# Grouped-query attention, layer norm, quantised feed-forward and second layer norm

A Trainium2 kernel in raw Bass, and a series of changes to it. Each change is traced through the code, then its result is given.

Each batch runs as a segment of 64 units: the tensor engine forms scores twice, once for row maxima and once transposed for `exp`, with the negated maxima stacked as extra contraction rows of `q_stack`. ScalarE writes `probs`, Pool sums its key slices into `prob_sum`, the tensor engine forms values in `o_bank` and sums in `z_bank`, and VectorE normalises. While one batch is in attention, the tail of the previous one runs: output projection, layer norm, rounding to integers, a transpose, the feed-forward matmul, rescaling and a second layer norm. Weights for the feed-forward are quantised during the first segment. Every engine has its own program, and counting semaphores such as `exp_done`, `z_done` and `round_done` order them.

## The inputs

The reference program's inputs, by name, type and shape:

~~~text
L0_attn_x: float32 [8, 512, 512]
L0_attn_Wq: float32 [512, 512]
L0_attn_Wk: float32 [512, 128]
L0_attn_Wv: float32 [512, 128]
L0_attn_Wo: float32 [512, 512]
L0_ffn_weight: float32 [512, 512]
L0_ffn_bias: float32 [512]
~~~

## The kernel

This version passes the check below. Parts that the changes do not touch are left out, as marked.

~~~python
from contextlib import ExitStack
import concourse.bass as bass
from concourse import mybir
F32 = mybir.dt.float32
F32R = mybir.dt.float32r
BF16 = mybir.dt.bfloat16
F16 = mybir.dt.float16
ALU = mybir.AluOpType
ACT = mybir.ActivationFunctionType
AX_X = mybir.AxisListType.X
P = 128
HEAD = 32
NKV = 4
LN_EPS = 1e-5
QMAX = 127.0
QMIN = -128.0
FREE = 1
ROUND = 12582912.0
HALF_BITS = 0x4200
HALF_AT, HALF_STEP = 3.0, 512.0
K, Q0, V, VT, Q1, Q2, Q3 = 4, 5, 6, 7, 8, 9, 10
FRONT = 11
SPLIT_AT = {0: 0, 1: 1, 2: 2, 3: 3, K: 4, Q0: 5, Q1: 6, Q2: 7, Q3: 8}
SPLITS = 9
Q_JOB = (Q0, Q1, Q2, Q3)
LEAD = 24
FIRST_LEAD = 16
FIRST_Q2_AFTER = (1, 5, 7, 9)
PV_AT = 1
MIDDLE = dict(
# ... lines 31 to 62 left out
FIRST = dict(
# ... lines 64 to 76 left out
LAST = dict(
# ... lines 78 to 108 left out
def plan_of(front, tail):
    return MIDDLE if front and tail else FIRST if front else LAST
WO_HI_ACT = (6, 8, 10, 13)
WO_LO_DVE = (9, 11, 12, 14)
PREPARE_DVE = 15
SPREAD_SCALES = 23
WEIGHT_T_PE = (26, 34, 42, 47)
LAST_HI_ACT = (37, 44, 60)
LAST_LO_DVE = (39, 47, 61)
LAST_WO_PE = (47, 57, 58)
LAST_STEPS = dict(res1=0, rstd1=0, norm1=4, bias=5, maxx=6, round=7, xqt=8, xq=9, ffn=10, rescale=12, res2=14,
                  rstd2=15, norm2=15)
LAST_TILE = 2
LAST_TAIL = [(step, t) for _, t, step in sorted((at + t * LAST_TILE, t, step) for t in range(4) for step, at in LAST_STEPS.items())]
def attention_ffn_kernel(nc, x, wq, wk, wv, wo, w_ffn, bias_ffn, out):
    B, S, D = x.shape
    KC = D // P
    QT = S // P
    GROUPS = D // (NKV * HEAD)
    STEPS = GROUPS * QT
    UNITS = STEPS * NKV
    SCALE = float(HEAD) ** -0.5
    STACK = 3 * HEAD
    STACK_M = STACK + 2
    STACKED = 16 * 3 * NKV
    ADDS = NKV * (QT - 1)
    PASSES = 3 * KC
    assert (D, S, GROUPS, QT, KC) == (512, 512, 4, 4, 4) and B % 2 == 0
    with ExitStack() as ctx:
        def sb(name, shape, dt=F32):
            return ctx.enter_context(nc.sbuf_tensor(name, shape, dt))
        def bank(name, n=1):
            return ctx.enter_context(nc.psum_tensor(name, [P, n, 512], F32))
        def sem(name):
            return ctx.enter_context(nc.semaphore(name))
        ident = sb("ident", [P, P])
        ident_half = sb("ident_half", [P, P], F16)
        ones = sb("ones", [P, P])
        wq_hi, wq_lo = (sb(f"wq_{h}", [P, KC, GROUPS, P], F32R) for h in ("hi", "lo"))
        wkv_hi, wkv_lo = (sb(f"wkv_{h}", [P, KC, 2, P], F32R) for h in ("hi", "lo"))
        wo_hi, wo_lo = (sb(f"wo_{h}", [P, GROUPS, D], F32R) for h in ("hi", "lo"))
        w_int = sb("w_int", [P, KC, D], BF16)
        w_scale = sb("w_scale", [P, D])
        bias = sb("bias", [P, D])
        x_tok = sb("x_tok", [P, QT, D])
        x_hi, x_lo = (sb(f"x_{h}", [P, KC, S], F32R) for h in ("hi", "lo"))
        q_parts = sb("q_parts", [P, 2, S])
        k_parts = sb("k_parts", [P, 2, S])
        q_stack = sb("q_stack", [P, GROUPS, NKV, S], F32R)
        k_stack = sb("k_stack", [P, 2, NKV, S], F32R)
        v_tok = sb("v_tok", [P, 2, QT, P])
        row_max = sb("row_max", [P, 2, NKV * QT])
        neg_max = sb("neg_max", [NKV * QT, 2, P])
        probs = sb("probs", [P, QT, NKV, S])
        prob_sum = sb("prob_sum", [P, NKV, S])
        inv_sum = sb("inv_sum", [P, S])
        one_ish = sb("one_ish", [P, S])
        o_norm = sb("o_norm", [P, 2, GROUPS, S])
        o_hi, o_lo = (sb(f"o_{h}", [P, GROUPS, P], F32R) for h in ("hi", "lo"))
        stats = sb("stats", [P, QT, 6])
        mv1, mv2 = sb("mv1", [P, QT, 2]), sb("mv2", [P, QT, 2])
        rs1, rs2 = sb("rs1", [P, QT, 4]), sb("rs2", [P, QT, 4])
        small = sb("small", [P, 3])
        stack_mark = sb("stack_mark", [P, 3])
        freed_mark = sb("freed_mark", [P, 6])
        x_scale = sb("x_scale", [P, QT, 3])
        w_stat = x_scale[:].rearrange("p t n -> p (t n)").rearrange("p (n c) -> p n c", c=KC)
        s_bank, st_bank = bank("s_bank", 2), bank("st_bank", 2)
        o_bank, z_bank, front_bank, tail_bank = (bank(n)[:, 0, :] for n in ("o_bank", "z_bank", "front_bank", "tail_bank"))
        y_sb, xn_sb, z_sb, u_sb = (sb(n, [P, D]) for n in ("y_sb", "xn_sb", "z_sb", "u_sb"))
        xq_sb = sb("xq_sb", [P, KC, P], BF16)
        one_set = dict(y=y_sb[:], xn=xn_sb[:], z=z_sb[:], u=u_sb[:], xq=xq_sb[:], bank=tail_bank)
        last_sets = [dict(y=x_tok[:, t, :], xn=probs[:, 0, t, :], z=probs[:, 1, t, :], u=probs[:, 2, t, :],
                          xq=probs[:, 3, t, 0:D // 2].bitcast(BF16).rearrange("p (c t) -> p c t", c=KC),
                          bank=(front_bank, s_bank[:, 0, :], s_bank[:, 1, :], tail_bank)[t]) for t in range(QT)]
        first_bank = {0: front_bank, 1: tail_bank, 2: s_bank[:, 0, :], 3: s_bank[:, 1, :], K: st_bank[:, 0, :],
# ... lines 185 to 196 left out
        q_stacked = [sem(f"q_stacked{i}") for i in range(GROUPS)]
        k_stacked = sem("k_stacked")
        first_k_stacked = [sem(f"first_k_stacked{j}") for j in range(NKV)]
        first_q_stacked = [sem(f"first_q_stacked{j}") for j in range(NKV)]
        first_q2_stacked = sem("first_q2_stacked")
        s_done, max_done = sem("s_done"), sem("max_done")
        mt_done, mh_done, ml_done = sem("mt_done"), sem("mh_done"), sem("ml_done")
        m_stacked = [sem(f"m_stacked{i}") for i in range(GROUPS)]
        st_done, exp_done, pv_done, o_read = sem("st_done"), sem("exp_done"), sem("pv_done"), sem("o_read")
        sum_done, z_done, ln_done, inv_done = sem("sum_done"), sem("z_done"), sem("ln_done"), sem("inv_done")
        correct_done, scaled_done, norm_done = sem("correct_done"), sem("scaled_done"), sem("norm_done")
        o_hi_done, o_lo_done, wo_done = sem("o_hi_done"), sem("o_lo_done"), sem("wo_done")
        last_hi_done, last_lo_done = sem("last_hi_done"), sem("last_lo_done")
        x_res_in, y_done, mv1_done, mv2_done = (sem(n) for n in ("x_res_in", "y_done", "mv1_done", "mv2_done"))
        rs1_done, rs2_done = sem("rs1_done"), sem("rs2_done")
        xn_done, xmax_done, xsc_done, xinv_done = sem("xn_done"), sem("xmax_done"), sem("xsc_done"), sem("xinv_done")
        xb_done, round_done, xqt_done, xqt_read = sem("xb_done"), sem("round_done"), sem("xqt_done"), sem("xqt_read")
        ffn_done, u_done, z2_done = (sem(n) for n in ("ffn_done", "u_done", "z2_done"))
        out_done, out_stored = sem("out_done"), sem("out_stored")
        def wait(eng, s, value):
            if not (isinstance(value, int) and value <= 0):
                eng.wait_ge(s, value)
        def leads_of(b, p, u):
            if isinstance(b, int) and b == 0 and u < LEAD - FIRST_LEAD:
                places = (FIRST_LEAD + 2 * u, FIRST_LEAD + 2 * u + 1)
            elif is_last(b) and u + LEAD >= UNITS:
                places = ()
            else:
                places = (u + LEAD,)
            for place in places:
                over, n = divmod(place, UNITS)
                yield b + over, (p + over) % 2, n // (QT * NKV), n // QT % NKV, n % QT
        def before(b, p, i):
            return (b, p, i - 1) if i else (b - 1, 1 - p, GROUPS - 1)
        def buffers(b, t):
            return last_sets[t] if isinstance(b, int) and b == B - 1 else one_set
        def is_last(b):
            return isinstance(b, int) and b == B - 1
        def stack_heads(eng, heads, dst, parts, done):
            for j in heads:
                for r, part in enumerate(parts):
                    eng.dma_start(dst[r * HEAD:(r + 1) * HEAD, j, :].bitcast(F32),
                                  part[j * HEAD:(j + 1) * HEAD, :]).then_inc(done, 16)
        def first_stack_k(eng, j):
            eng.wait_ge(front_lo, SPLIT_AT[K] + 1)
            hi, lo = k_parts[:, 0, :], k_parts[:, 1, :]
            stack_heads(eng, (j,), k_stack[:, 0, :, :], (hi, lo, hi), first_k_stacked[j])
        def first_stack_q(eng, j):
            eng.wait_ge(front_lo, SPLIT_AT[Q0] + 1)
            hi, lo = q_parts[:, 0, :], q_parts[:, 1, :]
            stack_heads(eng, (j,), q_stack[:, 0, :, :], (hi, hi, lo), first_q_stacked[j])
        block = ctx.enter_context(nc.Block())
        @block.tensor
        def _(pe):
            def share(part, parts):
                return range(PASSES * part // parts, PASSES * (part + 1) // parts)
            def passes(dst, a_hi, a_lo, b_hi, b_lo, numbers):
                for n in numbers:
                    c, m = divmod(n, 3)
                    left, right = ((a_hi, b_hi), (a_hi, b_lo), (a_lo, b_hi))[m]
                    last = nc.tensor.matmul(dst, left(c), right(c), start=(n == 0), stop=(n == PASSES - 1))
                return last
# ... lines 259 to 276 left out
            def front_in_turn(b, f, part, parts):
                if part == 0:
                    if f in (VT, Q1):
                        wait(pe, front_hi, b * FRONT + f)
                    else:
                        wait(pe, front_lo, b * SPLITS + (SPLIT_AT[Q0] + 1 if f == V else SPLIT_AT[f]))
                    if isinstance(b, int) and b == 0:
                        pe.wait_ge(wq_lo_done, GROUPS)
                front_job(b, f, front_bank, k_parts, share(part, parts) if f >= K and f != VT else range(PASSES))
            def scores(b, p, i, j, qt):
                if qt == 0 and isinstance(b, int) and b == 0 and i == 0:
                    pe.wait_ge(first_k_stacked[j], STACKED // NKV)
                    pe.wait_ge(first_q_stacked[j], STACKED // NKV)
                elif qt == 0:
                    pe.wait_ge(q_stacked[i], (b + 1) * STACKED)
                    if i == 0 and j == 0:
                        pe.wait_ge(k_stacked, (b + 1) * STACKED)
                wait(pe, max_done, b * UNITS + (i * NKV + j) * QT + qt - 1)
                nc.tensor.matmul(s_bank[:, qt % 2, :], q_stack[0:STACK, i, j, qt * P:(qt + 1) * P],
                                 k_stack[0:STACK, p, j, :], start=True, stop=True).then_inc(s_done, 1)
            def scores_t(b, p, u):
                i, kt, j = u // (QT * NKV), u // NKV % QT, u % NKV
                if kt == 0 and j == 0:
                    pe.wait_ge(m_stacked[i], (b + 1) * 32)
                wait(pe, exp_done, b * UNITS + u - 1)
                nc.tensor.matmul(st_bank[:, j % 2, :], k_stack[0:STACK_M, p, j, kt * P:(kt + 1) * P],
                                 q_stack[0:STACK_M, i, j, :], start=True, stop=True).then_inc(st_done, 1)
            def pv(b, p, s):
# ... lines 305 to 309 left out
                if kt == 0:
                    wait(pe, o_read, b * GROUPS + i)
                pe.wait_ge(exp_done, b * UNITS + (s + 1) * NKV)
                for j in range(NKV):
                    rows = slice(j * HEAD, (j + 1) * HEAD)
                    last = nc.tensor.matmul(o_bank[rows, :], v_tok[:, p, kt, rows], probs[:, kt, j, :],
                                            start=(kt == 0), stop=(kt == QT - 1), skip_group_check=True)
                last.then_inc(pv_done, 1)
            def sums(b, i):
                pe.wait_ge(ml_done, b * GROUPS + i + 2 if not (is_last(b) and i == GROUPS - 1) else B * GROUPS)
                apart = is_last(b) and i == GROUPS - 1
                pe.wait_ge(sum_done, (b * GROUPS + i) * ADDS + ADDS - (2 * NKV if apart else 0))
                addends = (prob_sum[:], probs[:, QT - 2], probs[:, QT - 1]) if apart else (prob_sum[:],)
                for n, addend in enumerate(addends):
                    for j in range(NKV):
                        last = nc.tensor.matmul(z_bank[j * HEAD:(j + 1) * HEAD, :], ones[:, 0:HEAD], addend[:, j, :],
                                                start=(n == 0), stop=(n == len(addends) - 1), skip_group_check=True)
                last.then_inc(z_done, 1)
            def max_t(b, i):
                wait(pe, correct_done, b * GROUPS + i - 1)
                pe.wait_ge(max_done, b * UNITS + (i + 1) * QT * NKV)
                nc.tensor.transpose(z_bank[0:NKV * QT, 0:P], row_max[:, i % 2, :], ident[:]).then_inc(mt_done, 1)
            def out_proj(b, t, part, parts):
                if part == 0:
                    pe.wait_ge(o_hi_done, b * QT + t + 1)
                    pe.wait_ge(o_lo_done, b * QT + t + 1)
                    pe.wait_ge(u_done, FREE + b * QT + t)
                last = passes(tail_bank, lambda g: o_hi[:, g, :], lambda g: o_lo[:, g, :], lambda g: wo_hi[:, g, :],
                              lambda g: wo_lo[:, g, :], share(part, parts))
                if part == parts - 1:
                    last.then_inc(wo_done, 1)
            def last_out_proj(t, first, end):
                if first == 0:
                    if t == 0:
                        pe.wait_ge(front_lo, B * SPLITS)
                    elif t < QT - 1:
                        pe.wait_ge(max_done, B * UNITS)
                    else:
                        pe.wait_ge(u_done, FREE + (B - 1) * QT)
                pe.wait_ge(last_hi_done, end)
                pe.wait_ge(last_lo_done, end)
                part_of = lambda m: (lambda g: m[:, g, t * P:(t + 1) * P])
                last = passes(last_sets[t]["bank"], part_of(x_hi), part_of(x_lo), lambda g: wo_hi[:, g, :],
                              lambda g: wo_lo[:, g, :], range(3 * first, 3 * end))
                if end == GROUPS:
                    last.then_inc(wo_done, 1)
            def xq_transpose(b, t):
                w = buffers(b, t)
                pe.wait_ge(round_done, b * QT + t + 1)
                low = w["y"].bitcast(F16).rearrange("p (n h) -> p h n", h=2)[:, 0, :]
                for c in range(KC):
                    last = nc.tensor.transpose(w["bank"].bitcast(F16)[:, c * P:(c + 1) * P], low[:, c * P:(c + 1) * P],
                                               ident_half[:])
                last.then_inc(xqt_done, 1)
            def ffn(b, t):
                w = buffers(b, t)
                pe.wait_ge(xqt_read, b * QT + t + 1)
                for c in range(KC):
                    last = nc.tensor.matmul(w["bank"], w["xq"][:, c, :], w_int[:, c, :], start=(c == 0), stop=(c == KC - 1))
                last.then_inc(ffn_done, 1)
            def spread_scales():
                pe.wait_ge(ident_set, 3)
                pe.wait_ge(w_diag_done, KC)
                for o in range(KC):
                    last = nc.tensor.matmul(tail_bank[:, o * P:(o + 1) * P], ones[:], xn_sb[:, o * P:(o + 1) * P],
                                            start=True, stop=True)
                last.then_inc(w_bcast, 1)
            def weight_transpose(c):
                if c == 0:
                    pe.wait_ge(w_clipped, KC)
                pe.wait_ge(w_t_read, c + 1)
                for o in range(KC):
                    last = nc.tensor.transpose(tail_bank[:, o * P:(o + 1) * P], wf_raw[:, o, c * P:(c + 1) * P], ident[:])
                last.then_inc(w_t_done, 1)
            def segment(b, p, front, tail):
                plan = plan_of(front, tail)
                for u in range(UNITS):
# ... lines 387 to 417 left out
                    if not tail and u == SPREAD_SCALES:
                        spread_scales()
            pe.wait_ge(ident_set, 2)
            for f in range(K):
                front_job(0, f, first_bank[f], None)
# ... lines 423 to 457 left out
        def _(act):
            def front_part(b, p, f, source, parts):
                act.wait_ge(front_done, b * FRONT + f + 1)
                if f < K:
                    last = nc.scalar.copy(x_hi[:, :, f * P:(f + 1) * P], source.rearrange("p (c t) -> p c t", c=KC))
                elif f == V:
                    last = nc.scalar.copy(parts[:, 0, :], source)
                elif f == VT:
                    last = nc.scalar.copy(v_tok[:, p, :, :], source.rearrange("p (t d) -> p t d", t=QT))
                else:
                    last = nc.scalar.copy(parts[:, 0, :].bitcast(F32R), source)
                last.then_inc(front_hi, 1)
            def front_in_turn(b, p, f):
                if f in Q_JOB:
                    n = Q_JOB.index(f)
                    wait(act, q_stacked[n - 1], (b + (n > 0)) * STACKED)
                if f == K:
                    wait(act, k_stacked, b * STACKED)
                if f == V:
                    act.wait_ge(k_stacked, (b + 1) * STACKED)
                front_part(b, p, f, front_bank, k_parts if f in (K, V) else q_parts)
            def first_front(f):
                front_part(0, 0, f, first_bank[f], first_parts.get(f, k_parts if f == K else q_parts))
            def wkv_part(n):
                act.wait_ge(wkv_in[n], 16)
                nc.scalar.copy(wkv_hi[:, :, n, :], wkv_raw[:, :, n * P:(n + 1) * P]).then_inc(wkv_hi_done, 1)
            def wq_part(i):
                act.wait_ge(wq_in, 16)
                nc.scalar.copy(wq_hi[:, :, i, :].rearrange("p c (j d) -> p c j d", j=NKV),
                               wq_raw.rearrange("p c (j i d) -> p i c j d", j=NKV, i=GROUPS)[:, i]).then_inc(wq_hi_done, 1)
            def last_split_hi(i):
                act.wait_ge(norm_done, (B - 1) * GROUPS + i + 1)
                act.wait_ge(front_done, B * FRONT)
                nc.scalar.copy(x_hi[:, i, :], o_norm[:, 1, i, :]).then_inc(last_hi_done, 1)
            def exp(b, u):
                i, kt, j = u // (QT * NKV), u // NKV % QT, u % NKV
                if j == 0:
                    wait(act, pv_done, b * STEPS + u // NKV - 3)
                    wait(act, sum_done, (b * GROUPS + i - 1) * ADDS + (NKV, NKV, 2 * NKV, 3 * NKV)[kt])
                    if isinstance(b, int) and b == 0 and i == 0:
                        act.wait_ge(*((wq_lo_done, GROUPS), (wkv_lo_done, 2), (q_stacked[1], STACKED),
                                      (q_stacked[2], STACKED))[kt])
                act.wait_ge(st_done, b * UNITS + u + 1)
                nc.scalar.activation(probs[:, kt, j, :], st_bank[:, j % 2, :], ACT.Exp, scale=SCALE).then_inc(exp_done, 1)
            def o_evacuate(b, p, i):
                act.wait_ge(pv_done, b * STEPS + (i + 1) * QT)
                if isinstance(b, int) and b == 0 and i == 0:
                    act.wait_ge(wo_lo_done, GROUPS)
                if isinstance(b, int) and b == 1 and i == 0:
                    act.wait_ge(w_t_done, KC)
                nc.scalar.mul(o_norm[:, p, i, :], o_bank, -1.0).then_inc(o_read, 1)
            def inverse(b, i):
                wait(act, norm_done, b * GROUPS + i)
                act.wait_ge(z_done, b * GROUPS + i + 1)
                nc.scalar.activation(inv_sum[:], z_bank, ACT.Ln).then_inc(ln_done, 1)
                act.wait_ge(ln_done, b * GROUPS + i + 1)
                nc.scalar.activation(inv_sum[:], inv_sum[:], ACT.Exp, scale=-1.0).then_inc(inv_done, 1)
            def max_hi(b, i):
                wait(act, m_stacked[i - 1], (b + (i > 0)) * 32)
                act.wait_ge(mt_done, b * GROUPS + i + 1)
                nc.scalar.mul(neg_max[:, 0, :].bitcast(F32R), z_bank[0:NKV * QT, 0:P], -1.0).then_inc(mh_done, 1)
            def o_split_hi(b, p, t):
                act.wait_ge(norm_done, (b + 1) * GROUPS)
                act.wait_ge(wo_done, FREE + b * QT + t)
                nc.scalar.copy(o_hi[:], o_norm[:, p, :, t * P:(t + 1) * P]).then_inc(o_hi_done, 1)
            def normalize1(b, t):
                w = buffers(b, t)
                act.wait_ge(rs1_done, b * QT + t + 1)
                if not is_last(b):
                    act.wait_ge(xb_done, FREE + b * QT + t)
                nc.scalar.activation(w["xn"], w["y"], ACT.Identity, bias=rs1[:, t, 2:3], scale=rs1[:, t, 1:2]).then_inc(xn_done, 1)
            def round_x(b, t):
                w = buffers(b, t)
                act.wait_ge(xinv_done, b * QT + t + 1)
                nc.scalar.activation(w["y"], w["xn"], ACT.Copy, bias=ROUND + HALF_BITS,
                                     scale=x_scale[:, t, 2:3]).then_inc(round_done, 1)
            def xq_evacuate(b, t):
                w = buffers(b, t)
                act.wait_ge(xqt_done, FREE + b * QT + t + 1)
                nc.scalar.activation(w["xq"], w["bank"].bitcast(F16)[:, 0:D].rearrange("p (c t) -> p c t", c=KC), ACT.Copy,
                                     bias=-HALF_AT * HALF_STEP, scale=HALF_STEP).then_inc(xqt_read, 1)
            def normalize2(b, t):
                w = buffers(b, t)
                act.wait_ge(rs2_done, b * QT + t + 1)
                nc.scalar.activation(w["u"], w["z"], ACT.Identity, bias=rs2[:, t, 2:3], scale=rs2[:, t, 1:2]).then_inc(out_done, 1)
            def segment(b, p, front, tail):
                plan = plan_of(front, tail)
                for u in range(UNITS):
                    exp(b, u)
                    if u in plan["o_act"]:
# ... lines 548 to 562 left out
                    for t in range(QT):
# ... lines 564 to 573 left out
                        if not tail and u == WEIGHT_T_PE[t] + 1:
                            act.wait_ge(w_t_done, t + 1)
                            nc.scalar.activation(w_int[:, t, :], tail_bank, ACT.Copy, bias=-ROUND).then_inc(w_t_read, 1)
                        if not tail and u == WO_HI_ACT[t]:
                            act.wait_ge(wo_in, 16 * NKV)
# ... lines 579 to 620 left out
        def _(dve):
            def front_part(b, f, source, parts):
                dve.wait_ge(front_hi, b * FRONT + f + 1)
                if f < K:
                    t = slice(f * P, (f + 1) * P)
                    last = nc.vector.tensor_tensor(x_lo[:, :, t], source.rearrange("p (c t) -> p c t", c=KC),
                                                   x_hi[:, :, t].bitcast(F32), ALU.subtract)
                else:
                    last = nc.vector.tensor_tensor(parts[:, 1, :].bitcast(F32R), source, parts[:, 0, :], ALU.subtract)
                last.then_inc(front_lo, 1)
            def first_front(f):
                front_part(0, f, first_bank[f], first_parts.get(f, k_parts if f == K else q_parts))
            def wkv_part(n):
                dve.wait_ge(wkv_hi_done, n + 1)
                nc.vector.tensor_tensor(wkv_lo[:, :, n, :], wkv_raw[:, :, n * P:(n + 1) * P],
                                        wkv_hi[:, :, n, :].bitcast(F32), ALU.subtract).then_inc(wkv_lo_done, 1)
            def wq_part(i):
                dve.wait_ge(wq_hi_done, i + 1)
                nc.vector.tensor_tensor(wq_lo[:, :, i, :].rearrange("p c (j d) -> p c j d", j=NKV),
                                        wq_raw.rearrange("p c (j i d) -> p i c j d", j=NKV, i=GROUPS)[:, i],
                                        wq_hi[:, :, i, :].bitcast(F32).rearrange("p c (j d) -> p c j d", j=NKV),
                                        ALU.subtract).then_inc(wq_lo_done, 1)
            def last_split_lo(i):
                dve.wait_ge(last_hi_done, i + 1)
                nc.vector.tensor_tensor(x_lo[:, i, :], o_norm[:, 1, i, :], x_hi[:, i, :].bitcast(F32),
                                        ALU.subtract).then_inc(last_lo_done, 1)
            def row_maxima(b, p, i, j, qt):
                if j == 0 and qt == 0:
                    wait(dve, mt_done, b * GROUPS + i - 1)
                dve.wait_ge(s_done, b * UNITS + (i * NKV + j) * QT + qt + 1)
                nc.vector.tensor_reduce(row_max[:, i % 2, j * QT + qt:j * QT + qt + 1], s_bank[:, qt % 2, :],
                                        AX_X, ALU.max).then_inc(max_done, 1)
            def max_lo(b, i):
                dve.wait_ge(mh_done, b * GROUPS + i + 1)
                nc.vector.scalar_tensor_tensor(out=neg_max[:, 1, :].bitcast(F32R), in0=z_bank[0:NKV * QT, 0:P],
                                               scalar=-1.0, in1=neg_max[:, 0, :], op0=ALU.mult,
                                               op1=ALU.subtract).then_inc(ml_done, 1)
            def correct(b, i):
                dve.wait_ge(inv_done, b * GROUPS + i + 1)
                wait(dve, norm_done, b * GROUPS + i)
                nc.vector.tensor_tensor(one_ish[:], z_bank, inv_sum[:], ALU.mult).then_inc(correct_done, 1)
            def scale_o(b, p, i):
                dve.wait_ge(o_read, b * GROUPS + i + 1)
                dve.wait_ge(inv_done, b * GROUPS + i + 1)
                nc.vector.tensor_tensor(o_norm[:, p, i, :], o_norm[:, p, i, :], inv_sum[:], ALU.mult).then_inc(scaled_done, 1)
            def normalize(b, p, i):
                dve.wait_ge(scaled_done, b * GROUPS + i + 1)
                dve.wait_ge(correct_done, b * GROUPS + i + 1)
                nc.vector.scalar_tensor_tensor(out=o_norm[:, p, i, :], in0=one_ish[:], scalar=2.0, in1=o_norm[:, p, i, :],
                                               op0=ALU.subtract, op1=ALU.mult).then_inc(norm_done, 1)
            def o_split_lo(b, p, t):
                dve.wait_ge(o_hi_done, b * QT + t + 1)
                nc.vector.tensor_tensor(o_lo[:], o_norm[:, p, :, t * P:(t + 1) * P], o_hi[:].bitcast(F32),
                                        ALU.subtract).then_inc(o_lo_done, 1)
            def residual1(b, t):
                w, n = buffers(b, t), b * QT + t
                if is_last(b):
                    dve.wait_ge(x_tok_in[t], B * 16 + 16)
                else:
                    dve.wait_ge(x_res_in, n * 16 + 16)
                dve.wait_ge(wo_done, FREE + n + 1)
                nc.vector.tensor_tensor(w["y"], w["bank"], w["y"], ALU.add).then_inc(y_done, 1)
            def statistics(t, source, mv, done):
                nc.vector.bn_stats(stats[:, t, :], source)
                dve.drain()
                nc.vector.bn_aggr(mv[:, t, :], stats[:, t, :]).then_inc(done, 1)
            def statistics1(b, t):
                dve.wait_ge(y_done, b * QT + t + 1)
                statistics(t, buffers(b, t)["y"], mv1, mv1_done)
            def scale_of_x(b, t):
                n = b * QT + t
                dve.wait_ge(xn_done, n + 1)
                nc.vector.tensor_reduce(x_scale[:, t, 0:1], buffers(b, t)["xn"], AX_X, ALU.max,
                                        apply_absolute_value=True).then_inc(xmax_done, 1)
                dve.wait_ge(xmax_done, n + 1)
                nc.vector.tensor_scalar(x_scale[:, t, 1:2], x_scale[:, t, 0:1], 1.0 / QMAX, 1e-12, ALU.mult,
                                        ALU.max).then_inc(xsc_done, 1)
                dve.wait_ge(xsc_done, n + 1)
                nc.vector.reciprocal(x_scale[:, t, 2:3], x_scale[:, t, 1:2]).then_inc(xinv_done, 1)
            def add_bias(b, t):
                w, n = buffers(b, t), b * QT + t
                dve.wait_ge(xn_done, n + 1)
                if not is_last(b):
                    dve.wait_ge(out_done, FREE + n)
                nc.vector.tensor_tensor(w["z"], w["xn"], bias[:], ALU.add).then_inc(xb_done, 1)
            def rescale(b, t):
                w, n = buffers(b, t), b * QT + t
                dve.wait_ge(ffn_done, n + 1)
                if not is_last(b):
                    dve.wait_ge(out_stored, FREE + n * 16)
                nc.vector.scalar_tensor_tensor(out=w["u"], in0=w["bank"], scalar=x_scale[:, t, 1:2],
                                               in1=w_scale[:], op0=ALU.mult, op1=ALU.mult).then_inc(u_done, 1)
            def residual2(b, t):
                w, n = buffers(b, t), b * QT + t
                dve.wait_ge(u_done, FREE + n + 1)
                dve.wait_ge(xb_done, FREE + n + 1)
                nc.vector.tensor_tensor(w["z"], w["u"], w["z"], ALU.add).then_inc(z2_done, 1)
            def statistics2(b, t):
                dve.wait_ge(z2_done, b * QT + t + 1)
                statistics(t, buffers(b, t)["z"], mv2, mv2_done)
            def prepare_ffn_weight(n):
# ... lines 722 to 727 left out
                elif n == KC:
                    dve.wait_ge(w_max_done, KC)
                    nc.vector.tensor_scalar(w_stat[:, 1, :], w_stat[:, 0, :], 1e-8, 1.0 / QMAX, ALU.max,
                                            ALU.mult).then_inc(w_stat_done, 1)
# ... lines 732 to 745 left out
            def segment(b, p, front, tail):
                plan = plan_of(front, tail)
                for u in range(UNITS):
# ... lines 749 to 765 left out
                    for t in range(QT):
# ... lines 767 to 782 left out
                        if not tail and u == WO_LO_DVE[t]:
                            dve.wait_ge(wo_hi_done, t + 1)
                            nc.vector.tensor_tensor(wo_lo[:, t, :], wo_raw[:, t, :], wo_hi[:, t, :].bitcast(F32),
                                                    ALU.subtract).then_inc(wo_lo_done, 1)
                        if not front and t < QT - 1 and u == LAST_LO_DVE[t]:
                            last_split_lo(t)
# ... lines 789 to 830 left out
                if step == "rescale":
                    rescale(B - 1, t)
                if step == "res2":
                    residual2(B - 1, t)
                    statistics2(B - 1, t)
        @block.gpsimd
        def _(pool):
            def add_probs(b, s, j):
                i, kt = divmod(s, QT)
                if kt == 1:
                    wait(pool, z_done, b * GROUPS + i)
                    first = probs[:, 0, j, :]
                else:
                    pool.wait_ge(sum_done, (b * GROUPS + i) * ADDS + (kt - 2) * NKV + j + 1)
                    first = prob_sum[:, j, :]
                pool.wait_ge(exp_done, b * UNITS + s * NKV + j + 1)
                nc.gpsimd.tensor_tensor(prob_sum[:, j, :], first, probs[:, kt, j, :], ALU.add).then_inc(sum_done, 1)
            def inv_std(n, t, mv, mv_done, rs, done):
                pool.wait_ge(mv_done, n + 1)
                nc.gpsimd.tensor_tensor(rs[:, t, 3:4], mv[:, t, 0:1], small[:, 2:3], ALU.mult)
                nc.gpsimd.tensor_tensor(rs[:, t, 0:1], mv[:, t, 1:2], small[:, 1:2], ALU.add)
                pool.drain()
                nc.gpsimd.tensor_tensor(rs[:, t, 1:2], rs[:, t, 0:1], small[:, 0:1], ALU.pow)
                pool.drain()
                nc.gpsimd.tensor_tensor(rs[:, t, 2:3], rs[:, t, 3:4], rs[:, t, 1:2], ALU.mult).then_inc(done, 1)
            def segment(b, front, tail):
                plan = plan_of(front, tail)
                for u in range(UNITS):
                    s, j = divmod(u, NKV)
                    for t in range(QT):
                        if tail and u == plan["rstd1_pool"][t]:
                            inv_std((b - 1) * QT + t, t, mv1, mv1_done, rs1, rs1_done)
                        if tail and u == plan["rstd2_pool"][t]:
                            inv_std((b - 1) * QT + t, t, mv2, mv2_done, rs2, rs2_done)
                    pb, ps = (b, s - 1) if s else (b - 1, STEPS - 1)
                    if ps % QT > 0 and (s > 0 or tail) and (front or s == 0 or ps < STEPS - 2):
                        add_probs(pb, ps, j)
            nc.gpsimd.memset(ident[:], 0.0).then_inc(ident_set, 1)
            pool.wait_ge(ident_set, 1)
            nc.gpsimd.affine_select(out=ident[:], in_=ident[:], compare_op=ALU.not_equal, fill=1.0, base=0,
                                    pattern=[[-1, P]], channel_multiplier=1).then_inc(ident_set, 1)
            pool.wait_ge(ident_set, 2)
            nc.gpsimd.tensor_copy(ident_half[:], ident[:]).then_inc(ident_set, 1)
            pool.wait_ge(consts_set, 3)
            for j in range(NKV):
                pool.dma_start(wo_raw[j * HEAD:(j + 1) * HEAD, :, :],
                               wo[j * P:(j + 1) * P, :].rearrange("(i r) n -> r i n", i=GROUPS)).then_inc(wo_in, 16)
            first_stack_k(pool, 2)
            first_stack_k(pool, 3)
            first_stack_q(pool, 3)
            pool.wait_ge(front_lo, SPLIT_AT[Q2] + 1)
            hi, lo = first_parts[Q2][:, 0, :], first_parts[Q2][:, 1, :]
            stack_heads(pool, range(NKV), q_stack[:, 2, :, :], (hi, hi, lo), first_q2_stacked)
            pool.wait_ge(m_stacked[0], 32)
            pool.dma_start(wf_raw, w_ffn.rearrange("(o p) d -> p o d", p=P)).then_inc(wf_in, 16)
            pool.dma_start(bias[:], bias_ffn.rearrange("(a n) -> a n", a=1).to_broadcast([P, D])).then_inc(bias_in, 16)
            for j in range(NKV):
                pool.wait_ge(first_k_stacked[j], STACKED // NKV)
                pool.wait_ge(first_q_stacked[j], STACKED // NKV)
            nc.gpsimd.memset(stack_mark[:, 0:1], 0.0).then_inc(k_stacked, STACKED)
            nc.gpsimd.memset(stack_mark[:, 1:2], 0.0).then_inc(q_stacked[0], STACKED)
            pool.wait_ge(first_q2_stacked, STACKED)
            nc.gpsimd.memset(stack_mark[:, 2:3], 0.0).then_inc(q_stacked[2], STACKED)
            segment(0, front=True, tail=False)
            with pool.Fori(1, B - 2, 2) as b:
# ... lines 896 to 898 left out
            for step, t in LAST_TAIL:
# ... lines 900 to 902 left out
                if step == "bias":
                    w = last_sets[t]
                    pool.wait_ge(xn_done, n + 1)
                    nc.gpsimd.tensor_tensor(w["z"], w["xn"], bias[:], ALU.add).then_inc(xb_done, 1)
                if step == "rstd2":
                    inv_std(n, t, mv2, mv2_done, rs2, rs2_done)
        @block.sync
        def _(sp):
            def load_x(b, t):
                wait(sp, front_done, (b - 1) * FRONT + t + 1)
                sp.dma_start(x_tok[:, t, :], x[b, t * P:(t + 1) * P, :]).then_inc(x_tok_in[t], 16)
            def stack_front(b, p, f, parts):
                sp.wait_ge(front_lo, b * SPLITS + SPLIT_AT[f] + 1)
                hi, lo = parts[:, 0, :], parts[:, 1, :]
                if f == K:
                    stack_heads(sp, range(NKV), k_stack[:, p, :, :], (hi, lo, hi), k_stacked)
                else:
                    i = Q_JOB.index(f)
                    stack_heads(sp, range(NKV), q_stack[:, i, :, :], (hi, hi, lo), q_stacked[i])
            def stack_max(b, i):
                sp.wait_ge(ml_done, b * GROUPS + i + 1)
                for n in range(2):
                    sp.dma_start(q_stack[STACK + n:STACK + n + 1, i, :, :].bitcast(F32), neg_max[:, n, :]).then_inc(m_stacked[i], 16)
            def load_residual(b, t):
                sp.wait_ge(xqt_done, FREE + b * QT + t)
                sp.dma_start(y_sb[:], x[b, t * P:(t + 1) * P, :]).then_inc(x_res_in, 16)
            def store(b, t):
                sp.wait_ge(out_done, FREE + b * QT + t + 1)
                sp.dma_start(out[b, t * P:(t + 1) * P, :], buffers(b, t)["u"]).then_inc(out_stored, 16)
# ... lines 932 to 976 left out
_INS = ["L0_attn_x", "L0_attn_Wq", "L0_attn_Wk", "L0_attn_Wv", "L0_attn_Wo", "L0_ffn_weight", "L0_ffn_bias"]
def kernel(**inputs):
# ... lines 979 to 984 left out
    for name in _INS:
        a = _np.ascontiguousarray(inputs[name])
        arrays[f"in_{name}"] = a
        args.append(nc.dram_tensor(f"in_{name}", a.shape, _mybir.dt.from_np(a.dtype), kind="ExternalInput").ap())
    shape = tuple(inputs["L0_attn_x"].shape)
    args.append(nc.dram_tensor("out_0", shape, _mybir.dt.float32, kind="ExternalOutput").ap())
# ... lines 991 to 994 left out
~~~

## The check

Each version is built for the chip and then run in the instruction-level simulator with its race detector on. The run must end, and the outputs must be finite and agree with the reference within bounds. A version can fail by a data race (a PSUM bank conflict among them), a semaphore race, a deadlock, NaN or inf, wrong values, a read of memory that it has not written, or a refusal by the build. The simulator fills memory that was never written with NaN and refuses most reads of bytes that still belong to an earlier tile.

## Change 1, to the kernel above

~~~diff
--- before.py
+++ after.py
@@ -4,7 +4,6 @@
 F32 = mybir.dt.float32
 F32R = mybir.dt.float32r
 BF16 = mybir.dt.bfloat16
-F16 = mybir.dt.float16
 ALU = mybir.AluOpType
 ACT = mybir.ActivationFunctionType
 AX_X = mybir.AxisListType.X
@@ -16,8 +15,6 @@
 QMIN = -128.0
 FREE = 1
 ROUND = 12582912.0
-HALF_BITS = 0x4200
-HALF_AT, HALF_STEP = 3.0, 512.0
 K, Q0, V, VT, Q1, Q2, Q3 = 4, 5, 6, 7, 8, 9, 10
 FRONT = 11
 SPLIT_AT = {0: 0, 1: 1, 2: 2, 3: 3, K: 4, Q0: 5, Q1: 6, Q2: 7, Q3: 8}
@@ -142,7 +139,6 @@
         def sem(name):
             return ctx.enter_context(nc.semaphore(name))
         ident = sb("ident", [P, P])
-        ident_half = sb("ident_half", [P, P], F16)
         ones = sb("ones", [P, P])
         wq_hi, wq_lo = (sb(f"wq_{h}", [P, KC, GROUPS, P], F32R) for h in ("hi", "lo"))
         wkv_hi, wkv_lo = (sb(f"wkv_{h}", [P, KC, 2, P], F32R) for h in ("hi", "lo"))
@@ -150,6 +146,7 @@
         w_int = sb("w_int", [P, KC, D], BF16)
         w_scale = sb("w_scale", [P, D])
         bias = sb("bias", [P, D])
+        w_stat = sb("w_stat", [P, 3, KC])
         x_tok = sb("x_tok", [P, QT, D])
         x_hi, x_lo = (sb(f"x_{h}", [P, KC, S], F32R) for h in ("hi", "lo"))
         q_parts = sb("q_parts", [P, 2, S])
@@ -356,10 +353,8 @@
             def xq_transpose(b, t):
                 w = buffers(b, t)
                 pe.wait_ge(round_done, b * QT + t + 1)
-                low = w["y"].bitcast(F16).rearrange("p (n h) -> p h n", h=2)[:, 0, :]
                 for c in range(KC):
-                    last = nc.tensor.transpose(w["bank"].bitcast(F16)[:, c * P:(c + 1) * P], low[:, c * P:(c + 1) * P],
-                                               ident_half[:])
+                    last = nc.tensor.transpose(w["bank"][:, c * P:(c + 1) * P], w["y"][:, c * P:(c + 1) * P], ident[:])
                 last.then_inc(xqt_done, 1)
             def ffn(b, t):
                 w = buffers(b, t)
@@ -368,7 +363,6 @@
                     last = nc.tensor.matmul(w["bank"], w["xq"][:, c, :], w_int[:, c, :], start=(c == 0), stop=(c == KC - 1))
                 last.then_inc(ffn_done, 1)
             def spread_scales():
-                pe.wait_ge(ident_set, 3)
                 pe.wait_ge(w_diag_done, KC)
                 for o in range(KC):
                     last = nc.tensor.matmul(tail_bank[:, o * P:(o + 1) * P], ones[:], xn_sb[:, o * P:(o + 1) * P],
@@ -529,13 +523,12 @@
             def round_x(b, t):
                 w = buffers(b, t)
                 act.wait_ge(xinv_done, b * QT + t + 1)
-                nc.scalar.activation(w["y"], w["xn"], ACT.Copy, bias=ROUND + HALF_BITS,
-                                     scale=x_scale[:, t, 2:3]).then_inc(round_done, 1)
+                nc.scalar.activation(w["y"], w["xn"], ACT.Copy, bias=ROUND, scale=x_scale[:, t, 2:3]).then_inc(round_done, 1)
             def xq_evacuate(b, t):
                 w = buffers(b, t)
                 act.wait_ge(xqt_done, FREE + b * QT + t + 1)
-                nc.scalar.activation(w["xq"], w["bank"].bitcast(F16)[:, 0:D].rearrange("p (c t) -> p c t", c=KC), ACT.Copy,
-                                     bias=-HALF_AT * HALF_STEP, scale=HALF_STEP).then_inc(xqt_read, 1)
+                nc.scalar.activation(w["xq"], w["bank"].rearrange("p (c t) -> p c t", c=KC), ACT.Copy,
+                                     bias=-ROUND).then_inc(xqt_read, 1)
             def normalize2(b, t):
                 w = buffers(b, t)
                 act.wait_ge(rs2_done, b * QT + t + 1)
@@ -869,8 +862,6 @@
             pool.wait_ge(ident_set, 1)
             nc.gpsimd.affine_select(out=ident[:], in_=ident[:], compare_op=ALU.not_equal, fill=1.0, base=0,
                                     pattern=[[-1, P]], channel_multiplier=1).then_inc(ident_set, 1)
-            pool.wait_ge(ident_set, 2)
-            nc.gpsimd.tensor_copy(ident_half[:], ident[:]).then_inc(ident_set, 1)
             pool.wait_ge(consts_set, 3)
             for j in range(NKV):
                 pool.dma_start(wo_raw[j * HEAD:(j + 1) * HEAD, :, :],
~~~

The rounded activations are now transposed as fp32 through `ident` instead of as fp16 halves through `ident_half`, with the half constants and the third `ident_set` step removed and a `w_stat` buffer declared. Two things are to be checked: whether `round_x`, `xq_transpose` and `xq_evacuate` agree on dtype, layout and bias, and whether the name `w_stat` denotes storage not in use as `x_scale` while weight statistics are live.

`round_x` now writes words equal to 12582912 + q, integers below 2^24 and therefore exact in fp32. `xq_transpose` moves four 128x128 fp32 blocks through `ident` into `w["bank"][:, c * P:(c + 1) * P]`, 512 words, one bank. `xq_evacuate` reads those words as fp32 in `(c t)` order and adds `-ROUND`, which leaves q; bf16 holds it exactly for |q| up to 127. `ident` counts two steps, and the tensor engine waits for `ident_set` 2 before its first `front_job`; the wait for 3 goes with the third step.

The new `w_stat = sb(...)` stands above `x_scale`, and the later line `w_stat = x_scale[:].rearrange(...)` rebinds the name, so it denotes the same twelve columns as before. `scale_of_x` writes them only behind `xn_done`, hence behind `rs1_done` from `inv_std`, which Pool issues only after segment 0. Pool leaves `segment(0, front=True, tail=False)` after `exp_done` 60, and ScalarE at u = 48 has waited for `w_t_done` 4, behind `w_clipped`. The idle buffer takes 48 bytes where `ident_half` gave back 256.

Verdict: it passes the check.

Result: the version passed the check.

## Change 2, on top of change 1

~~~diff
--- before.py
+++ after.py
@@ -128,7 +128,7 @@
     STACK = 3 * HEAD
     STACK_M = STACK + 2
     STACKED = 16 * 3 * NKV
-    ADDS = NKV * (QT - 1)
+    GATHERED = 16 * (QT - 2)
     PASSES = 3 * KC
     assert (D, S, GROUPS, QT, KC) == (512, 512, 4, 4, 4) and B % 2 == 0
     with ExitStack() as ctx:
@@ -167,9 +167,9 @@
         rs1, rs2 = sb("rs1", [P, QT, 4]), sb("rs2", [P, QT, 4])
         small = sb("small", [P, 3])
         stack_mark = sb("stack_mark", [P, 3])
+        gather_mark = sb("gather_mark", [P, 1])
         freed_mark = sb("freed_mark", [P, 6])
         x_scale = sb("x_scale", [P, QT, 3])
-        w_stat = x_scale[:].rearrange("p t n -> p (t n)").rearrange("p (n c) -> p n c", c=KC)
         s_bank, st_bank = bank("s_bank", 2), bank("st_bank", 2)
         o_bank, z_bank, front_bank, tail_bank = (bank(n)[:, 0, :] for n in ("o_bank", "z_bank", "front_bank", "tail_bank"))
         y_sb, xn_sb, z_sb, u_sb = (sb(n, [P, D]) for n in ("y_sb", "xn_sb", "z_sb", "u_sb"))
@@ -200,7 +200,8 @@
         mt_done, mh_done, ml_done = sem("mt_done"), sem("mh_done"), sem("ml_done")
         m_stacked = [sem(f"m_stacked{i}") for i in range(GROUPS)]
         st_done, exp_done, pv_done, o_read = sem("st_done"), sem("exp_done"), sem("pv_done"), sem("o_read")
-        sum_done, z_done, ln_done, inv_done = sem("sum_done"), sem("z_done"), sem("ln_done"), sem("inv_done")
+        pair_done, gathered = sem("pair_done"), sem("gathered")
+        z_done, ln_done, inv_done = sem("z_done"), sem("ln_done"), sem("inv_done")
         correct_done, scaled_done, norm_done = sem("correct_done"), sem("scaled_done"), sem("norm_done")
         o_hi_done, o_lo_done, wo_done = sem("o_hi_done"), sem("o_lo_done"), sem("wo_done")
         last_hi_done, last_lo_done = sem("last_hi_done"), sem("last_lo_done")
@@ -315,7 +316,10 @@
             def sums(b, i):
                 pe.wait_ge(ml_done, b * GROUPS + i + 2 if not (is_last(b) and i == GROUPS - 1) else B * GROUPS)
                 apart = is_last(b) and i == GROUPS - 1
-                pe.wait_ge(sum_done, (b * GROUPS + i) * ADDS + ADDS - (2 * NKV if apart else 0))
+                if apart:
+                    pe.wait_ge(pair_done, B * GROUPS * NKV)
+                else:
+                    pe.wait_ge(gathered, (b * GROUPS + i + 1) * GATHERED)
                 addends = (prob_sum[:], probs[:, QT - 2], probs[:, QT - 1]) if apart else (prob_sum[:],)
                 for n, addend in enumerate(addends):
                     for j in range(NKV):
@@ -487,7 +491,10 @@
                 i, kt, j = u // (QT * NKV), u // NKV % QT, u % NKV
                 if j == 0:
                     wait(act, pv_done, b * STEPS + u // NKV - 3)
-                    wait(act, sum_done, (b * GROUPS + i - 1) * ADDS + (NKV, NKV, 2 * NKV, 3 * NKV)[kt])
+                    if kt < 2:
+                        wait(act, pair_done, (b * GROUPS + i) * NKV)
+                    else:
+                        wait(act, gathered, (b * GROUPS + i - 1) * GATHERED + 16 * (kt - 1))
                     if isinstance(b, int) and b == 0 and i == 0:
                         act.wait_ge(*((wq_lo_done, GROUPS), (wkv_lo_done, 2), (q_stacked[1], STACKED),
                                       (q_stacked[2], STACKED))[kt])
@@ -830,14 +837,19 @@
         def _(pool):
             def add_probs(b, s, j):
                 i, kt = divmod(s, QT)
-                if kt == 1:
-                    wait(pool, z_done, b * GROUPS + i)
-                    first = probs[:, 0, j, :]
+                wait(pool, z_done, b * GROUPS + i)
+                pool.wait_ge(exp_done, b * UNITS + s * NKV + j + 1)
+                nc.gpsimd.tensor_tensor(prob_sum[:, j, :], probs[:, 0, j, :], probs[:, kt, j, :], ALU.add).then_inc(pair_done, 1)
+            def gather_probs(b, s):
+                i, kt = divmod(s, QT)
+                pool.drain()
+                if kt == 2:
+                    pool.wait_ge(pair_done, (b * GROUPS + i + 1) * NKV)
                 else:
-                    pool.wait_ge(sum_done, (b * GROUPS + i) * ADDS + (kt - 2) * NKV + j + 1)
-                    first = prob_sum[:, j, :]
-                pool.wait_ge(exp_done, b * UNITS + s * NKV + j + 1)
-                nc.gpsimd.tensor_tensor(prob_sum[:, j, :], first, probs[:, kt, j, :], ALU.add).then_inc(sum_done, 1)
+                    pool.wait_ge(gathered, (b * GROUPS + i) * GATHERED + 16 * (kt - 2))
+                pool.wait_ge(exp_done, b * UNITS + (s + 1) * NKV)
+                nc.gpsimd.tensor_tensor(gather_mark[:], small[:, 0:1], small[:, 0:1], ALU.add)
+                pool.dma_start(prob_sum[:], probs[:, kt, :, :], accum_op=ALU.add).then_inc(gathered, 16)
             def inv_std(n, t, mv, mv_done, rs, done):
                 pool.wait_ge(mv_done, n + 1)
                 nc.gpsimd.tensor_tensor(rs[:, t, 3:4], mv[:, t, 0:1], small[:, 2:3], ALU.mult)
@@ -856,8 +868,10 @@
                         if tail and u == plan["rstd2_pool"][t]:
                             inv_std((b - 1) * QT + t, t, mv2, mv2_done, rs2, rs2_done)
                     pb, ps = (b, s - 1) if s else (b - 1, STEPS - 1)
-                    if ps % QT > 0 and (s > 0 or tail) and (front or s == 0 or ps < STEPS - 2):
+                    if ps % QT == 1 and (s > 0 or tail):
                         add_probs(pb, ps, j)
+                    if ps % QT > 1 and j == 0 and (s > 0 or tail) and (front or s == 0 or ps < STEPS - 2):
+                        gather_probs(pb, ps)
             nc.gpsimd.memset(ident[:], 0.0).then_inc(ident_set, 1)
             pool.wait_ge(ident_set, 1)
             nc.gpsimd.affine_select(out=ident[:], in_=ident[:], compare_op=ALU.not_equal, fill=1.0, base=0,
~~~

Pool now adds only the first two `probs` slices into `prob_sum`, accumulating DMAs add the other two, `pair_done` and `gathered` replace `sum_done`, and the `w_stat` view is dropped. Two things are to be checked: whether each accumulating DMA starts only after every earlier write of `prob_sum` has landed, and whether `exp` overwrites a `probs` slice only after its add or gather has read it.

`add_probs` writes four slices of `prob_sum` per group, each adding 1 to `pair_done`. The kt 2 gather waits for `(b * GROUPS + i + 1) * NKV`, all four of its group. The kt 3 gather waits for `(b * GROUPS + i) * GATHERED + 16`, with `GATHERED` 32. The Trainium skill's DMA page says only the full 16 shows that all data landed, and that DMAs sharing a semaphore can fill each other's count. Here one is in flight at a time: the next group's `add_probs` waits for `z_done`, and `sums` waits for 32 per group. `pool.drain()` separates the writes of `gather_mark`.

`exp` for kt 0 and 1 waits for `pair_done` at `(b * GROUPS + i) * NKV`, every pair add of earlier groups. For kt 2 and 3 it waits for the previous group's base plus 16 and plus 32, the gather that read that slice. In the last group, `ps < STEPS - 2` drops the kt 2 gather, the kt 3 one would come only in a following segment, and `sums` takes the two slices as addends behind `pair_done`. The declared `w_stat` has the dropped view's `[P, 3, KC]` shape.

Verdict: it passes the check.

Result: the version passed the check.

## Change 3, on top of change 1

~~~diff
--- before.py
+++ after.py
@@ -169,7 +169,6 @@
         stack_mark = sb("stack_mark", [P, 3])
         freed_mark = sb("freed_mark", [P, 6])
         x_scale = sb("x_scale", [P, QT, 3])
-        w_stat = x_scale[:].rearrange("p t n -> p (t n)").rearrange("p (n c) -> p n c", c=KC)
         s_bank, st_bank = bank("s_bank", 2), bank("st_bank", 2)
         o_bank, z_bank, front_bank, tail_bank = (bank(n)[:, 0, :] for n in ("o_bank", "z_bank", "front_bank", "tail_bank"))
         y_sb, xn_sb, z_sb, u_sb = (sb(n, [P, D]) for n in ("y_sb", "xn_sb", "z_sb", "u_sb"))
@@ -363,6 +362,7 @@
                     last = nc.tensor.matmul(w["bank"], w["xq"][:, c, :], w_int[:, c, :], start=(c == 0), stop=(c == KC - 1))
                 last.then_inc(ffn_done, 1)
             def spread_scales():
+                pe.wait_ge(ident_set, 3)
                 pe.wait_ge(w_diag_done, KC)
                 for o in range(KC):
                     last = nc.tensor.matmul(tail_bank[:, o * P:(o + 1) * P], ones[:], xn_sb[:, o * P:(o + 1) * P],
~~~

The view of `x_scale` named `w_stat` is removed, so the declared buffer is used, and `spread_scales` waits for `ident_set` to reach 3. Two things are to be checked: whether every use of `w_stat` fits the shape and index order of the declared buffer, and whether the increments of `ident_set` in this version reach the value that `spread_scales` awaits.

The removed view split the twelve columns of `x_scale` as `(n c)` with `c=KC`, so its shape was `[P, 3, 4]`. The declared buffer is `sb("w_stat", [P, 3, KC])`, the same shape and index order, and it is already allocated. `w_stat[:, 1, :]` and `w_stat[:, 0, :]` each name four columns in either. This place holds.

Pool's setup adds to `ident_set` twice: once with the `memset` of `ident` and once with `affine_select`. The next Pool line is `pool.wait_ge(consts_set, 3)`, so the count stands at 2. The tensor engine passes `pe.wait_ge(ident_set, 2)`, starts segment 0, and at u = `SPREAD_SCALES` = 23 enters `spread_scales`, where it needs 3.

Its program is in order, so no later `scores_t` or `scores` is issued. `st_done` stops, and ScalarE parks in `exp`; `exp_done` stops, and Pool parks in `add_probs`; `s_done` stops, and VectorE gets no further than its next `row_maxima`. Pool's setup lies behind it and cannot add a third step, so every engine waits on the tensor engine and the program deadlocks.

Verdict: it deadlocks.

Result: the version deadlocked.

~~~text
DeadlockException: Deadlock detected!
simulate(): machine quiescent with 14 timeline(s) still parked — deadlock:
  The program has branches, so an instruction said to be still to come may never run.
  Core 0: PE is stuck at I-399 (EventSemaphore, just before kernel.py:368): ident_set (Sem101) is 2 and must be >= 3. Everything found on this core that adds to it has run; PL I-6298 (TensorScalarAffineSelect, kernel.py:863) is the last in program order.
  Core 0: ACT is stuck at I-3116 (Activation, kernel.py:495): st_done (Sem152) is 24 and must be >= 25. PE I-4
~~~

## Change 4, to the kernel above

~~~diff
--- before.py
+++ after.py
@@ -368,7 +368,6 @@
                     last = nc.tensor.matmul(w["bank"], w["xq"][:, c, :], w_int[:, c, :], start=(c == 0), stop=(c == KC - 1))
                 last.then_inc(ffn_done, 1)
             def spread_scales():
-                pe.wait_ge(ident_set, 3)
                 pe.wait_ge(w_diag_done, KC)
                 for o in range(KC):
                     last = nc.tensor.matmul(tail_bank[:, o * P:(o + 1) * P], ones[:], xn_sb[:, o * P:(o + 1) * P],
~~~

The wait for `ident_set` to reach 3 is removed from `spread_scales`. Two things are to be checked: whether the Pool copy into `ident_half` is still ordered before the first `xq_transpose` reads it, and whether all that `spread_scales` itself reads, `ones` and `xn_sb`, is covered by `w_diag_done` and the earlier waits of the tensor engine.

The copy `nc.gpsimd.tensor_copy(ident_half[:], ident[:])` precedes Pool's `segment(0, front=True, tail=False)`. The first `xq_transpose` waits for `round_done` 1; `round_x` waits for `xinv_done` 1; that follows `xn_done` 1; `normalize1` waits for `rs1_done` 1. The last instruction of `inv_std` adds it, in a segment with `tail`, later in Pool's program than the copy and behind two `pool.drain()` calls. A drain holds until earlier Pool work has finished, so the copy is complete, and the chain of waits carries that to the tensor engine.

`spread_scales` multiplies `ones[:]` by `xn_sb[:, o * P:(o + 1) * P]`. Between `ident_set` 2, already awaited before the first `front_job`, and 3 lies one Pool instruction, the copy, which writes `ident_half` only. Pool reaches it having waited on `ident_set` alone, so the removed wait carried no order for `ones` or `xn_sb`. `w_diag_done` at `KC` still guards the diagonals, and whatever ordered `ones` before still does. A third increment that nobody awaits blocks nothing.

Verdict: it passes the check.

Result: the version passed the check.

## Change 5, on top of change 4

~~~diff
--- before.py
+++ after.py
@@ -356,10 +356,8 @@
             def xq_transpose(b, t):
                 w = buffers(b, t)
                 pe.wait_ge(round_done, b * QT + t + 1)
-                low = w["y"].bitcast(F16).rearrange("p (n h) -> p h n", h=2)[:, 0, :]
                 for c in range(KC):
-                    last = nc.tensor.transpose(w["bank"].bitcast(F16)[:, c * P:(c + 1) * P], low[:, c * P:(c + 1) * P],
-                                               ident_half[:])
+                    last = nc.tensor.transpose(w["bank"][:, c * P:(c + 1) * P], w["y"][:, c * P:(c + 1) * P], ident[:])
                 last.then_inc(xqt_done, 1)
             def ffn(b, t):
                 w = buffers(b, t)
~~~

`xq_transpose` now transposes the whole fp32 words of `w["y"]` through `ident` instead of their low fp16 halves through `ident_half`. Two things are to be checked: whether the tensor engine has waited for the finished `ident` before this read, and whether the dtype, layout and offset with which `xq_evacuate` reads `w["bank"]` match what the transpose leaves there.

`ident` is finished by Pool's `affine_select`, which brings `ident_set` to 2. The tensor engine's `pe.wait_ge(ident_set, 2)` stands before its first `front_job`, so every later transpose in its program reads a finished `ident`. The first place holds.

`round_x` still uses `bias=ROUND + HALF_BITS`, so each word of `w["y"]` has the bit pattern 0x4B404200 + q. The new transpose leaves whole words in `w["bank"]`, 128 per chunk. `xq_evacuate` still reads `w["bank"].bitcast(F16)[:, 0:D]`: 512 halves, which are words 0 to 255. Element (c, t) is therefore a half of word 64c + t // 2.

For odd t it is the upper half 0x4B40, which is 14.5 in fp16, and 14.5 * 512 - 1536 gives 5888 whatever q is. For even t it is an integer, of the wrong place except at (0, 0): (1, 0) takes chunk 0, token 64. Chunks 2 and 3, in words 256 to 511, are never read. All values are finite, nothing is unordered, and `ffn` multiplies a wrong `xq`, so the outputs are wrong.

Verdict: it gives wrong values.

Result: the version gave wrong values.

~~~text
output 0 (8, 512, 512): relative error 1.411e+00 (under 2e-2 is asked for); farthest at (0, 491, 491): -2.791749954223633 for 16.494918823242188
~~~

## Change 6, to the kernel above

~~~diff
--- before.py
+++ after.py
@@ -529,8 +529,7 @@
             def round_x(b, t):
                 w = buffers(b, t)
                 act.wait_ge(xinv_done, b * QT + t + 1)
-                nc.scalar.activation(w["y"], w["xn"], ACT.Copy, bias=ROUND + HALF_BITS,
-                                     scale=x_scale[:, t, 2:3]).then_inc(round_done, 1)
+                nc.scalar.activation(w["y"], w["xn"], ACT.Copy, bias=ROUND, scale=x_scale[:, t, 2:3]).then_inc(round_done, 1)
             def xq_evacuate(b, t):
                 w = buffers(b, t)
                 act.wait_ge(xqt_done, FREE + b * QT + t + 1)
~~~

The bias in `round_x` becomes `ROUND` alone, without `HALF_BITS`. Two things are to be checked: whether the low halves of `w["y"]`, read as fp16, pass through the transpose with `ident_half` as finite values for every rounded integer, negative ones included, and whether `HALF_AT` and `HALF_STEP` in `xq_evacuate` map those halves back to the integers.

`scale_of_x` divides the row's largest magnitude by `QMAX`, so the rounded q lies between -127 and 127. With `bias=ROUND` a word of `w["y"]` is 12582912 + q, bit pattern 0x4B400000 + q. `xq_transpose` takes the low half of each word as fp16. For q from 0 to 127 that half is 0x0000 to 0x007F, zero or a finite subnormal.

For negative q the addition borrows from the upper half: q = -1 gives 0x4B3FFFFF and q = -127 gives 0x4B3FFF81. The low halves 0xFFFF and 0xFF81 have all exponent bits set and a nonzero mantissa, so each negative integer is a NaN in fp16. `normalize1` centres the rows, so negative values are plentiful. The transpose through `ident_half` carries them into `w["bank"]`, which is `tail_bank` in `one_set`.

The second place fails too: a half of q * 2^-24, times `HALF_STEP`, minus 1536, is about -1536 rather than q. That reading comes in `xq_evacuate`, after `xqt_done`; the NaNs stand in `tail_bank` before it.

Verdict: it produces NaN or inf.

Result: the version produced NaN or inf.

~~~text
NonfiniteError: tail_bank has 32454 nan elements, 49.5208740234375%
~~~
